# A change to a kernel

A Trainium2 kernel in raw Bass. Each change is traced through the code before it is run; then its result is given, and at the end why.

## The inputs

From the reference program:

~~~python
kernel_name = 'mk_hybrid_d2_jaxref_r8_3f3c28'
~~~

The reference program's inputs, by name, type and shape:

~~~text
L0_attn_a_x: float32 [4, 1024, 128]
L0_attn_a_W_in: float32 [128, 128]
L0_attn_a_b_in: float32 [128]
L0_attn_a_log_A: float32 [16, 8]
L0_attn_a_B_p: float32 [16, 8]
L0_attn_a_C_p: float32 [16, 8]
L0_attn_a_W_out: float32 [128, 128]
L0_attn_a_b_out: float32 [128]
L0_attn_a_gamma: float32 [128]
L0_attn_a_beta: float32 [128]
L0_attn_b_Wq: float32 [128, 128]
L0_attn_b_bq: float32 [128]
L0_attn_b_Wk: float32 [128, 128]
L0_attn_b_bk: float32 [128]
L0_attn_b_Wv: float32 [128, 128]
L0_attn_b_bv: float32 [128]
L0_ffn_gate: float32 [128, 8]
L0_ffn_experts_w1: float32 [8, 128, 512]
L0_ffn_experts_w2: float32 [8, 512, 128]
L0_ffn_experts_w3: float32 [8, 128, 512]
L1_attn_a_Wq: float32 [128, 128]
L1_attn_a_bq: float32 [128]
L1_attn_a_Wk: float32 [128, 128]
L1_attn_a_bk: float32 [128]
L1_attn_a_Wv: float32 [128, 128]
L1_attn_a_bv: float32 [128]
L1_attn_a_Wp: float32 [128, 128]
L1_attn_a_bp: float32 [128]
L1_attn_a_rel_bias_table: float32 [32, 16]
L1_attn_b_w_qkv: float32 [128, 3072]
L1_attn_b_w_out: float32 [1024, 128]
L1_attn_b_ln_g: float32 [128]
L1_attn_b_ln_b: float32 [128]
L1_attn_b_mem_beta: float32 [1, 16, 1, 1]
L1_ffn_w_router: float32 [128, 4]
L1_ffn_w_v: float32 [4, 128, 1024]
L1_ffn_w_proj: float32 [4, 512, 128]
~~~

## The kernel

This version passes the check below. Parts that the changes do not touch are left out, as marked.

~~~python
from contextlib import ExitStack
import concourse.bass as bass
from concourse import mybir
F32 = mybir.dt.float32
U32 = mybir.dt.uint32
I32 = mybir.dt.int32
ALU = mybir.AluOpType
ACT = mybir.ActivationFunctionType
AX_X = mybir.AxisListType.X
P = 128
BATCH, SEQ = 4, 1024
NT = BATCH * SEQ // P
CT = 4
CHUNK = CT * P
NC_ = NT // CT
EPS = 1e-5
class Scope:
    def __init__(self, nc, ctx, prefix):
        self.nc, self.ctx, self.prefix, self.sems = nc, ctx, prefix, []
    def sb(self, name, shape, dt=F32):
        return self.ctx.enter_context(self.nc.sbuf_tensor(f"{self.prefix}_{name}", shape, dt))
    def ps(self, name, shape, dt=F32):
        return self.ctx.enter_context(self.nc.psum_tensor(f"{self.prefix}_{name}", shape, dt))
    def sem(self, name):
        self.sems.append(self.nc.alloc_semaphore(f"{self.prefix}_{name}"))
        return self.sems[-1]
# ... lines 27 to 29 left out
class Chain:
    def __init__(self, eng, sem, base=0):
        self.eng, self.sem, self.base, self.n = eng, sem, base, 0
    def mark(self, ins):
        self.n += 1
        return ins.then_inc(self.sem, 1)
    def wait(self):
        hold(self.eng, self.sem, self.base + self.n)
    def link(self, ins):
        self.mark(ins)
        self.wait()
# ... lines 41 to 45 left out
def bl(ap, n):
    return ap.unsqueeze(2).to_broadcast([ap.shape[0], ap.shape[1], n])
def tile_of(t, n):
    return t[:, bass.ds(n, 1), :].rearrange("p a d -> p (a d)")
def some(k):
    return not isinstance(k, int) or k > 0
def load_and_constants(nc, g, x):
    with ExitStack() as ctx:
# ... lines 54 to 57 left out
        with nc.Block() as block:
            @block.sync
            def _(sp):
                xs = x.rearrange("b (n p) d -> p (b n) d", p=P)
                for c in range(NC_):
                    sp.dma_start(g.X[:, CT * c:CT * c + CT, :], xs[:, CT * c:CT * c + CT, :]).then_inc(x_loaded, 16)
                g.load_weights(sp)
            @block.gpsimd
            def _(pool):
                nc.gpsimd.memset(g.ident[:], 0.0).then_inc(zeroed, 1)
                nc.gpsimd.memset(g.eps[:], EPS)
                nc.gpsimd.memset(g.ones[:], 1.0)
                nc.gpsimd.iota(g.iota8[:], pattern=[[1, 8]], base=0, channel_multiplier=0,
                               allow_small_or_imprecise_dtypes=True)
                pool.wait_ge(zeroed, 1)
                nc.gpsimd.affine_select(out=g.ident[:], in_=g.ident[:], compare_op=ALU.not_equal, fill=1.0,
                                        base=0, pattern=[[-1, P]], channel_multiplier=1)
            @block.vector
            def _(dve):
                dve.wait_ge(x_loaded, 16 * NC_)
                for n in range(NT):
                    last = nc.vector.bn_stats(raw[:, n, :], g.X[:, n, :])
                last.then_inc(stats_done, 1)
                dve.wait_ge(stats_done, 1)
                for n in range(NT):
                    nc.vector.bn_aggr(g.MV[:, n, :], raw[:, n, :])
# ... lines 84 to 90 left out
        self.std_ready, self.rs_ready = s.sem("std_ready"), s.sem("rs_ready")
# ... lines 92 to 106 left out
        last = nc.vector.bn_stats(raw[:, k, :], tile_of(g.X, c * CT + k))
    ch.link(last)
    for k in range(CT):
        last = nc.vector.bn_aggr(g.mv4[:, k, :], raw[:, k, :])
    ch.link(last)
    return nc.vector.tensor_copy(g.MV[:, bass.ds(c * CT, CT), :], g.mv4[:])
def ssm_layer(nc, g, w_in_t, b_in, log_a, b_p, c_p, w_out_t, b_out, gamma, beta):
    with ExitStack() as ctx:
# ... lines 115 to 129 left out
        setup, chain, e_ready = s.sem("setup"), s.sem("chain"), s.sem("e_ready")
        consts_ready = s.sem("consts_ready")
        xn_ready, xn_turned, xt_ready = s.sem("xn_ready"), s.sem("xn_turned"), s.sem("xt_ready")
        h_ready, bh_ready, y_ready, o_ready = s.sem("h_ready"), s.sem("bh_ready"), s.sem("y_ready"), s.sem("o_ready")
        mv_ready, so_ready, o_used = s.sem("mv_ready"), s.sem("so_ready"), s.sem("o_used")
        STEPS = 8
        with nc.Block() as block:
            @block.sync
            def _(sp):
                for dst, src in ((win[:], w_in_t), (wout[:], w_out_t),
                                 (cols[:, 0:1], b_in.rearrange("(p a) -> p a", a=1)),
                                 (cols[:, 1:2], log_a.rearrange("h (d a) -> (h d) a", a=1)),
                                 (cols[:, 2:3], b_p.rearrange("h (d a) -> (h d) a", a=1)),
                                 (cols[:, 3:4], c_p.rearrange("h (d a) -> (h d) a", a=1)),
                                 (rows[:, 0, :], gamma.partition_broadcast(P)),
                                 (rows[:, 1, :], beta.partition_broadcast(P))):
                    sp.dma_start(dst, src).then_inc(loaded, 16)
                for k in range(CT):
                    sp.dma_start(bo4[:, k, :], b_out.rearrange("(a n) -> a n", a=1)).then_inc(loaded, 16)
            @block.scalar
            def _(act):
                norm.act_std(act)
                act.wait_ge(loaded, 16 * 12)
                nc.scalar.activation(cols[:, 6:7], cols[:, 1:2], ACT.Exp).then_inc(e_ready, 1)
                act.wait_ge(consts_ready, 1)
                def incoming(c):
                    act.wait_ge(xn_turned, c + 1)
                    nc.scalar.activation(xt[:], ps_t[:], ACT.Copy).then_inc(xt_ready, 1)
                    act.wait_ge(h_ready, c + 1)
                    act.wait_ge(y_ready, c + 1)
                    nc.scalar.activation(bh[:], ps_h[:], ACT.Identity, bias=cols[:, 5:6], scale=cols[:, 2:3]).then_inc(bh_ready, 1)
                def outgoing(c):
                    act.wait_ge(mv_ready, c + 1)
                    nc.scalar.activation(so[:], mv[:, :, 1], ACT.Sqrt, bias=g.eps[:, 0:1]).then_inc(so_ready, 1)
                incoming(0)
                with act.Fori(1, NC_) as c:
                    incoming(c)
                    outgoing(c - 1)
                outgoing(NC_ - 1)
            @block.tensor
            def _(pe):
                pe.wait_ge(consts_ready, 1)
                with pe.Fori(0, NC_ // 2) as i:
                    for u in range(2):
                        c = i * 2 + u
                        pe.wait_ge(xn_ready, c + 1)
                        for k in range(CT):
                            last = nc.tensor.transpose(ps_t[:, k * P:k * P + P], norm.xn[:, k, :], g.ident[:])
                        last.then_inc(xn_turned, 1)
                        pe.wait_ge(xt_ready, c + 1)
                        pe.wait_ge(y_ready, c + 1)
                        nc.tensor.matmul(ps_h[:], win[:], xt[:], start=True, stop=True).then_inc(h_ready, 1)
                        pe.wait_ge(y_ready, c + 2)
                        pe.wait_ge(o_used, c + 1)
                        nc.tensor.matmul(ps_o[:].rearrange("p a b -> p (a b)"), g.ones[0:1, :], bo4[:].rearrange("p a b -> p (a b)"), start=True, stop=False, skip_group_check=True)
                        for k in range(CT):
                            last = nc.tensor.matmul(ps_o[:, k, :], y[:, u, k * P:k * P + P], woc[:], start=False, stop=True, skip_group_check=True)
                        last.then_inc(o_ready, 1)
            @block.vector
            def _(dve):
# ... lines 190 to 204 left out
                def outgoing(c):
# ... lines 206 to 221 left out
                    xc = g.X[:, bass.ds(c * CT, CT), :]
# ... lines 223 to 225 left out
                norm.dve_rows(0).then_inc(xn_ready, 1)
                scan(0, 0)
                with dve.Fori(0, NC_ // 2 - 1) as i:
                    for u in range(2):
                        c = i * 2 + (u + 1)
                        norm.dve_rows(c).then_inc(xn_ready, 1)
                        outgoing(c - 1)
                        scan(c, 1 - u)
                norm.dve_rows(NC_ - 1).then_inc(xn_ready, 1)
                outgoing(NC_ - 2)
# ... lines 236 to 248 stand in the diff
        s = Scope(nc, ctx, name)
        std, rstd = s.sb("std", [P, NT]), s.sb("rstd", [P, NT])
        xn = s.sb("xn", [P, NT, P])
        xt = s.sb("xt", [P, 4, CHUNK])
        lg = s.sb("logits", [P, NT, E])
# ... lines 254 to 260 stand in the diff
        keep, upto, rank = s.sb("keep", [P, E, NT]), s.sb("upto", [P, E, NT]), s.sb("rank", [P, E, NT])
        place = s.sb("place", [P, top, NT, E])
# ... lines 263 to 275 stand in the diff
        xs, xst = s.sb("xs", [P, XS, P]), s.sb("xst", [P, 2, P])
        sg, hid = s.sb("sg", [P, 2, CHUNK]), s.sb("hid", [P, 2, CHUNK])
        up_w = s.sb("up_w", [P, WS, 2 * CHUNK])
        ys = s.sb("ys", [P, YS, P])
        got = s.sb("got", [P, top, NT, P])
        raw = s.sb("raw", [P, NT, 6])
        xn_rows = nc.dram_tensor(f"{name}_x", (NT * P, P), F32).ap()
        y_rows = nc.dram_tensor(f"{name}_y", (K * P + SLOTS * P, P), F32).ap()
# ... lines 284 to 300 stand in the diff
            @block.sync
            def _(sp):
                rows = xn_rows.rearrange("(p n) d -> p n d", n=NT)
# ... lines 304 to 323 stand in the diff
                nc.gpsimd.memset(later[:], -1.0).then_inc(S["made"], 1)
                nc.gpsimd.memset(keep[:], 1.0).then_inc(S["made"], 1)
                nc.gpsimd.memset(ones_bf[:], 1.0).then_inc(S["made"], 1)
                pool.wait_ge(S["made"], 3)
                nc.gpsimd.affine_select(out=later[:], in_=later[:], compare_op=ALU.is_ge, fill=0.0,
# ... lines 329 to 344 stand in the diff
                    if n >= XS:
                        pool.wait_ge(S["x_turned"], n - XS + 1)
                    nc.gpsimd.indirect_dma_start(out=xs[:, n % XS, :], out_offset=None, in_=xn_rows[:, :],
                                                 in_offset=bass.IndirectOffsetOnAxis(ap=token_at[:, n:n + 1], axis=0)).then_inc(xs_loaded[n % XS], 16)
                def scatter(n):
                    pool.wait_ge(S["y_copied"], n + 1)
# ... lines 351 to 354 left out
                pool.wait_ge(S["place_ready"], 1)
# ... lines 356 to 359 left out
                for c in range(NC_):
                    if pool_adds(c):
                        if top == 2:
                            pool.wait_ge(S["first_added"], c + 1)
                            pool.wait_ge(S["weighted"], c + 1)
                        else:
                            pool.wait_ge(y_loaded[c], top * 16)
                        xc = g.X[:, c * CT:c * CT + CT, :]
                        nc.gpsimd.tensor_tensor(xc, xc, got[:, top - 1, c * CT:c * CT + CT, :], ALU.add).then_inc(S["x_ready"], 1)
            @block.scalar
            def _(act):
                nc.scalar.activation(std[:], g.MV[:, :, 1], ACT.Sqrt, bias=g.eps[:, 0:1]).then_inc(S["std_ready"], 1)
                act.wait_ge(S["made"], MADE)
                nc.scalar.activation(later_bf[:], later[:], ACT.Copy).then_inc(S["later_ready"], 1)
                for c in range(NC_):
                    act.wait_ge(S["xn_turned"], c + 1)
                    if c >= 4:
                        act.wait_ge(S["lg_ready"], c - 3)
                    nc.scalar.activation(xt[:, c % 4, :], ps[:, c % 4, :], ACT.Copy).then_inc(S["xt_ready"], 1)
# ... lines 379 to 384 stand in the diff
                def silu(n):
                    act.wait_ge(S["g_ready"], n + 1)
# ... lines 387 to 398 stand in the diff
                        for t in range(c * CT, c * CT + CT):
                            last = nc.scalar.activation(got[:, 1, t, :], got[:, 1, t, :], ACT.Copy, scale=w_all[:, 1, t:t + 1])
                        last.then_inc(S["weighted"], 1)
            @block.tensor
            def _(pe):
                def turn(c):
                    pe.wait_ge(S["xn_ready"], c + 1)
                    if c >= 4:
                        pe.wait_ge(S["xt_ready"], c - 3)
                    for k in range(CT):
                        last = nc.tensor.transpose(ps[:, c % 4, k * P:k * P + P], xn[:, c * CT + k, :], g.ident[:])
                    last.then_inc(S["xn_turned"], 1)
                def logits(c):
                    pe.wait_ge(S["xt_ready"], c + 1)
                    for k in range(CT):
                        last = nc.tensor.matmul(ps_l[:, c * CT + k, :], xt[:, c % 4, k * P:k * P + P], gate_w[:], start=True, stop=True)
                    last.then_inc(S["lg_ready"], 1)
                pe.wait_ge(g.weights_loaded, weights)
                turn(0)
                turn(1)
                for c in range(2, NC_):
                    turn(c)
                    logits(c - 2)
                logits(NC_ - 2)
                logits(NC_ - 1)
# ... lines 424 to 436 stand in the diff
                        pe.wait_ge(S["xst_ready"], n)
                    nc.tensor.transpose(ps[:, 4, 0:P], xs[:, n % XS, :], g.ident[:]).then_inc(S["x_turned"], 1)
                def expert_of(n):
                    return nc.values_load(table_e[0:1, n:n + 1], engines=(mybir.EngineType.PE,), min_val=0, max_val=E - 1,
                                          skip_runtime_bounds_check_because="table_e counts the experts that end before a slot and is cut at E - 1 by VectorE")
# ... lines 442 to 445 left out
                def rows(n, e):
                    pe.wait_ge(S["hid_ready"], n + 1)
                    if n:
                        pe.wait_ge(S["y_copied"], n)
                    for j in range(IB):
                        last = nc.tensor.matmul(ps[:, 5, 0:P], hid[:, n % 2, j * P:j * P + P], down(e, j), start=(j == 0), stop=(j == IB - 1))
                    last.then_inc(S["y_ready"], 1)
                pe.wait_ge(S["table_ready"], 1)
                turn_rows(0)
                turn_rows(1)
                e, before = expert_of(0), None
                for n in range(SLOTS):
# ... lines 458 to 464 stand in the diff
                    up(n, CHUNK, 2 + n % 2).then_inc(S["u_ready"], 1)
                    after = expert_of(n + 1) if n + 1 < SLOTS else None
                    if n + 2 < SLOTS:
# ... lines 468 to 470 left out
                    before, e = e, after
                rows(SLOTS - 1, before)
            @block.vector
            def _(dve):
                ch = Chain(dve, S["chain"])
                dve.wait_ge(S["std_ready"], 1)
                ch.link(nc.vector.reciprocal(rstd[:], std[:]))
                for c in range(NC_):
                    for t in range(c * CT, c * CT + CT):
# ... lines 480 to 491 stand in the diff
                    if r:
                        ch.link(nc.vector.scalar_tensor_tensor(lg[:], hot[:, 0], -3.0e38, ps_l, ALU.mult, ALU.add))
                    ch.link(nc.vector.tensor_reduce(best[:, r], here, AX_X, ALU.max))
                    ch.link(nc.vector.tensor_tensor(is_best[:], here, bl(best[:, r], E), ALU.is_equal))
# ... lines 496 to 507 stand in the diff
                total = upto[:, :, NT - 1]
                ch.link(nc.vector.tensor_scalar(tiles[:], total, 63.5, 1.0 / P, ALU.add, ALU.mult))
# ... lines 510 to 514 left out
                ch.link(nc.vector.scalar_tensor_tensor(rank[:], bl(start[:], NT), float(P), rank[:], ALU.mult, ALU.add))
                for r in range(top):
                    last = nc.vector.tensor_tensor(place[:, r], hot[:, r], rank[:].rearrange("p e t -> p t e"), ALU.mult)
                ch.link(last)
# ... lines 519 to 546 stand in the diff
                    ch.link(nc.vector.reciprocal(w_all[:, 0, :], wsum[:]))
                    ch.link(nc.vector.tensor_tensor(w_all[:, 1, :], w_all[:, 0, :], ex[:], ALU.mult))
                def hidden(n):
                    dve.wait_ge(S["silu_ready"], n + 1)
                    dve.wait_ge(S["u_ready"], n + 1)
                    if n >= 2:
                        dve.wait_ge(S["y_ready"], n - 1)
                    nc.vector.tensor_tensor(hid[:, n % 2, :], sg[:, n % 2, :], ps[:, 2 + n % 2, :], ALU.mult).then_inc(S["hid_ready"], 1)
                def rows(n):
                    dve.wait_ge(S["y_ready"], n + 1)
                    if n >= YS:
                        dve.wait_ge(y_stored[n % YS], n // YS * 16)
                    nc.vector.tensor_copy(ys[:, n % YS, :], ps[:, 5, 0:P]).then_inc(S["y_copied"], 1)
# ... lines 560 to 564 left out
                def fold(c):
                    dve.wait_ge(y_loaded[c], top * 16)
                    if top == 2:
                        for t in range(c * CT, c * CT + CT):
                            last = nc.vector.scalar_tensor_tensor(g.X[:, t, :], got[:, 0, t, :], w_all[:, 0, t:t + 1], g.X[:, t, :], ALU.mult, ALU.add)
# ... lines 570 to 581 stand in the diff
                    for t in range(c * CT, c * CT + CT):
                        nc.vector.bn_aggr(g.MV[:, t, :], raw[:, t, :])
# ... lines 584 to 591 stand in the diff
    LM = 64
    RUN = SEQ // LM
    PER = P // RUN
    WIN = LM - PER
    with ExitStack() as ctx:
# ... lines 597 to 602 left out
        nmx, sums, rs = s.sb("nmx", [P, TB, 2]), s.sb("sums", [P, TB, 2]), s.sb("rs", [P, TB, 2])
        eq, ek = s.sb("eq", [P, 4, P]), s.sb("ek", [P, 4, P])
        kk, k3 = s.sb("kk", [P, 4, P]), s.sb("k3", [P, 4, P])
        bias = s.sb("bias", [P, 3 * P])
# ... lines 607 to 611 left out
        loaded, made, chain, spread = (s.sem(n) for n in ("loaded", "made", "chain", "spread"))
        xn_ready, turned, copied = s.sem("xn_ready"), s.sem("turned"), s.sem("copied")
# ... lines 614 to 616 left out
        o_ready, x_added = s.sem("o_ready"), s.sem("x_added")
# ... lines 618 to 620 left out
        with nc.Block() as block:
            @block.sync
            def _(sp):
                for i, (m, b) in enumerate(((wq, bq), (wk, bk), (wv, bv))):
                    sp.dma_start(w[:, i, :], m).then_inc(loaded, 16)
                    sp.dma_start(brow[:, i, :], b.rearrange("(a n) -> a n", a=1)).then_inc(loaded, 16)
            @block.gpsimd
            def _(pool):
                nc.gpsimd.memset(avg[:], 1.0 / RUN).then_inc(made, 1)
                pool.wait_ge(made, 1)
                nc.gpsimd.affine_select(out=avg[:], in_=avg[:], compare_op=ALU.is_ge, fill=0.0, base=RUN * WIN,
                                        pattern=[[-RUN, WIN + LM]], channel_multiplier=1).then_inc(made, 1)
                pool.wait_ge(made, 2)
                nc.gpsimd.affine_select(out=avg[:], in_=avg[:], compare_op=ALU.is_ge, fill=0.0, base=RUN - 1 - RUN * WIN,
                                        pattern=[[RUN, WIN + LM]], channel_multiplier=-1).then_inc(made, 1)
            @block.scalar
            def _(act):
# ... lines 638 to 662 left out
            def _(pe):
# ... lines 664 to 716 left out
            def _(dve):
# ... lines 718 to 773 left out
def causal_layer(nc, g, wq, bq, wk, bk, wv, bv, wp, bp, table, wq_sw, bq_sw, wk_sw, bk_sw, rope, onehot):
    H, D = 16, 8
    TB = SEQ // P
    NP = 3
# ... lines 778 to 785 left out
    BF = mybir.dt.bfloat16
    blocks = [(q4, kt) for q4 in range(2) for kt in range(4 * q4 + 4)]
    NB = len(blocks)
    NS = NB * G4
    ROWS = G4 * TB
    QUOTA = [2, 2, 2, 3, 4, 4, 4, 3, 2, 2, 2, 2]
    LAG = 3
# ... lines 793 to 877 left out
    with ExitStack() as ctx:
# ... lines 879 to 907 left out
        ps = s.ps("ps", [P, 8, 512])
        dram_bias = nc.dram_tensor("scratch_bias", (2, H, 384), F32).ap()
        dram_toeplitz = nc.dram_tensor("scratch_toeplitz", (2, H, P, W2), F32).ap()
        dram_piece = nc.dram_tensor("scratch_piece", (2, 2, NP, D, H, SEQ), BF).ap()
        table_loaded, loaded, bias_made, bias_stored, bias_loaded = (s.sem(n) for n in ("table_loaded", "loaded", "bias_made", "bias_stored", "bias_loaded"))
        bias1, bias_rest1, bias2, bias_split, ident_ready = (s.sem(n) for n in ("bias1", "bias_rest1", "bias2", "bias_split", "ident_ready"))
        wide_made, std_ready, rs_ready = s.sem("wide_made"), s.sem("std_ready"), s.sem("rs_ready")
        filled, zeroed = s.sem("filled"), s.sem("zeroed")
        chain = s.sem("chain")
        xn_ready, xt_ready = s.sem("xn_ready"), s.sem("xt_ready")
# ... lines 918 to 925 left out
        y_copied, yy_ready, oT_ready, x_added = (s.sem(n) for n in ("y_copied", "yy_ready", "oT_ready", "x_added"))
# ... lines 927 to 981 left out
            def _(pool):
                nc.gpsimd.memset(zero_row, 0.0).then_inc(filled, 1)
                pool.wait_ge(filled, 1)
                nc.gpsimd.memset(table_sb[32:33, :], 1.0).then_inc(filled, 1)
                for k in range(3):
                    pool.wait_ge(filled, 2 + k)
                    nc.gpsimd.memset(stacks[64:KM, k, 1], 1.0).then_inc(filled, 1)
                pool.wait_ge(filled, 5)
                nc.gpsimd.memset(vp[:, :, :, :, D:D + 1], 1.0).then_inc(filled, 1)
                pool.wait_ge(filled, 6)
                nc.gpsimd.memset(m_far[:], NEG).then_inc(filled, 1)
# ... lines 993 to 1254 left out
def memory_layer(nc, g, wq, wq_sw, wk, wk_sw, wv, w_out, ln_g, ln_b, mem_beta, rope):
    H, D, SEG = 16, 64, 32
    W = SEQ // SEG
    QH = 4
    NQ = H // QH
    PB = QH // 2
    SCALE = D ** -0.5
    E1 = D + 1
    PR, NU, SC = 0, PB * E1, 2 * PB * E1
    N = W * NQ
    with ExitStack() as ctx:
# ... lines 1266 to 1268 left out
        wv_s = s.sb("wv", [P, H * D])
# ... lines 1270 to 1273 left out
        gate = s.sb("gate", [P, 3, H])
# ... lines 1275 to 1283 left out
        s1 = s.sb("s1", [P, QH, SEG])
# ... lines 1285 to 1292 left out
        ps = s.ps("ps", [P, 8, 512])
# ... lines 1294 to 1301 left out
        S = {n: s.sem(n) for n in names}
# ... lines 1303 to 1333 left out
        with nc.Block() as block:
            @block.sync
            def _(sp):
                for i, m in enumerate((wq, wq_sw, wk, wk_sw)):
                    sp.dma_start(w4[:, i], m.rearrange("d (n f) -> d n f", f=P)).then_inc(S["loaded"], 16)
                sp.dma_start(wv_s[:], wv).then_inc(S["loaded"], 16)
                sp.dma_start(wo[:], w_out.rearrange("(n f) d -> f n d", f=P)).then_inc(S["loaded"], 16)
                sp.dma_start(lncol[:, 0:1], ln_g.rearrange("(p a) -> p a", a=1)).then_inc(S["loaded"], 16)
                sp.dma_start(lncol[:, 1:2], ln_b.rearrange("(p a) -> p a", a=1)).then_inc(S["loaded"], 16)
                sp.dma_start(cs[:], rope).then_inc(S["loaded"], 16)
                sp.dma_start(gate[:, 0, :], mem_beta.rearrange("a h b c -> (a h b c)").partition_broadcast(P)).then_inc(S["loaded"], 16)
# ... lines 1345 to 1421 left out
            def _(pe):
# ... lines 1423 to 1452 left out
                def learn(j):
# ... lines 1454 to 1464 left out
                    for blk in range(PB):
                        for parity in range(2):
                            half = slice(D * parity, D * parity + D)
                            for b in range(BATCH):
                                tok = slice(SEG * b, SEG * b + SEG)
# ... lines 1470 to 1516 left out
            def _(dve):
# ... lines 1518 to 1560 left out
                    nc.vector.tensor_tensor(pairs(uu[:, r, :, 0:D]), sorted_heads(values_of(j)), pairs(u1[:]), ALU.subtract).then_inc(S["u_ready"], 1)
# ... lines 1562 to 1604 left out
def build(nc, a, out):
    with ExitStack() as ctx:
        s = Scope(nc, ctx, "g")
        g = Globals()
        g.X = s.sb("x", [P, NT, P])
        g.MV, g.mv4 = s.sb("mv", [P, NT, 2]), s.sb("mv4", [P, CT, 2])
        g.ident, g.ones = s.sb("ident", [P, P]), s.sb("ones", [P, P])
        g.eps, g.iota8 = s.sb("eps", [P, 1]), s.sb("iota8", [P, 8])
        g.stored = s.sem("stored")
# ... lines 1614 to 1646 stand in the diff
            lambda: landmark_layer(nc, g, *(a["L0_attn_b_" + n] for n in ("Wq", "bq", "Wk", "bk", "Wv", "bv"))),
            lambda: l0_experts("ffn1"),
# ... lines 1649 to 1655 stand in the diff
                first_weights.close()
# ... lines 1657 to 1667 stand in the diff
    T, D = 1024, 8
    inv = (1.0 / 10000.0 ** (np.arange(0, D, 2, dtype=np.float32) / D)).astype(np.float32)
    ang = (np.arange(T, dtype=np.float32)[None, :] * inv[:, None]).astype(np.float32)
# ... lines 1671 to 1720 left out
~~~

## The check

Each version is built for the chip and then run in the instruction-level simulator with its race detector on. The run must end, and the outputs must be finite and agree with the reference within bounds. A version can fail by a data race, a semaphore race, a deadlock, NaN or inf, wrong values, a read of memory that it has not written, or a refusal by the build. The simulator fills memory that was never written with NaN and refuses most reads of bytes that still belong to an earlier tile. The race detector takes semaphore waits and drains, with what follows from them, as order. Queue order serves between TensorE's matmuls and transposes, except in the row-tile case below; on another engine it does not order a compute instruction's write after an earlier compute instruction's read, whatever the distance. It also counts as data races, when nothing orders them, two engines on one PSUM bank and 32-partition quadrant, reads included; two matmuls from different row tiles of one tiling mode into one bank and quadrant; and two Pool instructions in which different Q7 cores both read or both write the same 16 partitions, the cores being counted from each operand's start partition. A wait on an engine's compute instruction covers its earlier compute instructions. Most reads of SBUF or PSUM bytes last written under another tensor's name are refused, padding included.

## Change 1, to the kernel above

~~~diff
--- before.py
+++ after.py
@@ -236,13 +236,15 @@
                 scan(NC_ - 1, 1)
                 outgoing(NC_ - 1)
         s.clear()
-def expert_layer(nc, g, name, experts, top, weights, gate_w, up_of, down):
-    BF = mybir.dt.bfloat16
+def expert_layer(nc, g, name, experts, top, weights, gate_w, up_of, down, result=None):
+    BF, HF = mybir.dt.bfloat16, mybir.dt.float16
     IB = 4
     E = experts
     K = top * NT
     SLOTS = K + E
     HALF = 12582912.0
+    TOKENS = NT * P
+    MID = TOKENS // 2
     GROUPS = K // CT
     XS, YS, WS = 6, 4, 3
     with ExitStack() as ctx:
@@ -254,7 +256,7 @@
         best, is_best = s.sb("best", [P, 2, NT]), s.sb("is_best", [P, NT, E])
         first = s.sb("first", [P, NT])
         hot = s.sb("hot", [P, 2, NT, E])
-        hots = s.sb("hots", [P, E, NT], BF)
+        hots = s.sb("hots", [P, NT, E], BF)
         w_all, ex, wsum = s.sb("w_all", [P, 2, NT]), s.sb("ex", [P, NT]), s.sb("wsum", [P, NT])
         countdown = s.sb("countdown", [P, E])
         later, later_bf, ones_bf = s.sb("later", [P, P]), s.sb("later_bf", [P, P], BF), s.sb("ones_bf", [P, P], BF)
@@ -263,13 +265,14 @@
         tiles, done, start = s.sb("tiles", [P, E]), s.sb("done", [P, E]), s.sb("start", [P, E])
         dest, tile_no, row_no = s.sb("dest", [P, top, NT]), s.sb("tile_no", [P, top, NT]), s.sb("row_no", [P, top, NT])
         col_id, slot_id = s.sb("col_id", [P, P]), s.sb("slot_id", [P, SLOTS])
-        col_bf, slot_bf = s.sb("col_bf", [P, P], BF), s.sb("slot_bf", [P, SLOTS], BF)
-        p1, rp, ratio = s.sb("p1", [P, 1]), s.sb("rp", [P, 1]), s.sb("ratio", [P, K])
+        slot_hf = s.sb("slot_hf", [P, SLOTS], HF)
+        upper, code = s.sb("upper", [P, 1]), s.sb("code", [P, NT])
+        steps = s.sb("steps", [P, P])
         spare_row = s.sb("spare_row", [P, SLOTS])
-        oh_row = s.sb("oh_row", [P, K, P], BF)
-        oh_ab = s.sb("oh_ab", [P, K, 2, SLOTS], BF)
-        sums = s.sb("sums", [P, 2, SLOTS])
-        late, tok, yrow, spare = (s.sb(n, [P, SLOTS]) for n in ("late", "tok", "yrow", "spare"))
+        signs = s.sb("signs", [P, K, P], HF)
+        coded = s.sb("coded", [P, K, SLOTS], HF)
+        sums, codes = s.sb("sums", [P, top, SLOTS]), s.sb("codes", [P, top, SLOTS])
+        held, past_mid, tok, second, spare = (s.sb(n, [P, SLOTS]) for n in ("held", "past_mid", "tok", "second", "spare"))
         token_at, result_at = s.sb("token_at", [P, SLOTS], U32), s.sb("result_at", [P, SLOTS], U32)
         past, slot_e = s.sb("past", [1, SLOTS, E]), s.sb("slot_e", [1, SLOTS])
         table_e = s.sb("table_e", [1, SLOTS], I32)
@@ -284,17 +287,16 @@
         ps = s.ps("ps", [P, 8, 512])
         ps_l = ps[:, 6, 0:NT * E].rearrange("p (t e) -> p t e", e=E)
         ps_rank, ps_count = (ps[:, 7, i * NT * E:(i + 1) * NT * E].rearrange("p (e t) -> p e t", e=E) for i in range(2))
-        names = ("std_ready", "made", "later_ready", "ids_ready", "chain", "xn_ready", "xn_stored", "xn_turned", "xt_ready",
-                 "lg_ready", "hots_ready", "ranks_ready", "gap_ready", "ex_ready", "oh_ready", "oha_ready", "oh_summed", "table_ready", "place_ready",
-                 "x_turned", "xst_ready", "g_ready", "u_ready", "silu_ready", "hid_ready", "y_ready", "y_copied",
-                 "first_added", "weighted", "x_ready")
+        ps_sums, ps_codes = (ps[:, b, 0:top * SLOTS].rearrange("p (r n) -> p r n", r=top) for b in (6, 7))
+        names = ("std_ready", "made", "steps_made", "later_ready", "ids_ready", "chain", "xn_ready", "xn_stored", "xn_turned", "xt_ready",
+                 "lg_ready", "hots_ready", "ranks_ready", "gap_ready", "ex_ready", "tiles_ready", "signs_ready", "coded_ready", "summed", "sums_ready", "codes_ready", "experts_ready", "table_ready", "place_ready",
+                 "up_copied", "x_turned", "xst_ready", "g_ready", "u_ready", "silu_ready", "hid_ready", "y_ready", "y_copied",
+                 "first_added", "weighted", "x_ready", "x_added")
         S = {n: s.sem(n) for n in names}
         xs_loaded = [s.sem(f"xs_loaded{k}") for k in range(XS)]
-        up_loaded = [s.sem(f"up_loaded{k}") for k in range(WS)]
         y_stored = [s.sem(f"y_stored{k}") for k in range(YS)]
         y_loaded = [s.sem(f"y_loaded{c}") for c in range(NC_)]
-        MADE = 11
-        up_loads = len(up_of(up_w[:, 0, :], 0))
+        MADE = 14
         def pool_adds(c):
             return top == 2 or c % 2 == 1
         with nc.Block() as block:
@@ -304,20 +306,20 @@
                 for c in range(NC_):
                     sp.wait_ge(S["xn_ready"], c + 1)
                     sp.dma_start(rows[:, c * CT:c * CT + CT, :], xn[:, c * CT:c * CT + CT, :]).then_inc(S["xn_stored"], 16)
-                sp.wait_ge(S["table_ready"], 1)
-                for n in range(SLOTS):
-                    e = nc.values_load(table_e[0:1, n:n + 1], engines=(mybir.EngineType.SP,), min_val=0, max_val=E - 1,
-                                       skip_runtime_bounds_check_because="table_e counts the experts that end before a slot and is cut at E - 1 by VectorE")
-                    if n >= WS:
-                        sp.wait_ge(S["u_ready"], n - WS + 1)
-                    for dst, src in up_of(up_w[:, n % WS, :], e):
-                        sp.dma_start(dst, src).then_inc(up_loaded[n % WS], 16)
                 for k in range(YS):
                     sp.wait_ge(y_stored[k], len(range(k, SLOTS, YS)) * 16)
-                results = y_rows[0:K * P, :].rearrange("(p r n) d -> p r n d", r=top, n=NT)
+                results = y_rows[0:K * P, :].rearrange("(r p n) d -> p r n d", r=top, n=NT)
                 for c in range(NC_):
                     for r in range(top):
                         sp.dma_start(got[:, r, c * CT:c * CT + CT, :], results[:, r, c * CT:c * CT + CT, :]).then_inc(y_loaded[c], 16)
+                if result is not None:
+                    for c in range(NC_):
+                        if pool_adds(c):
+                            sp.wait_ge(S["x_ready"], c + 1 if top == 2 else c // 2 + 1)
+                        else:
+                            sp.wait_ge(S["x_added"], c // 2 + 1)
+                        sp.dma_start(result[:, c * CT:c * CT + CT, :], g.X[:, c * CT:c * CT + CT, :]).then_inc(g.stored, 16)
+                    sp.wait_ge(g.stored, NC_ * 16)
             @block.gpsimd
             def _(pool):
                 approx = dict(allow_small_or_imprecise_dtypes=True)
@@ -329,16 +331,21 @@
                                         base=0, pattern=[[-1, P]], channel_multiplier=1).then_inc(S["made"], 1)
                 nc.gpsimd.memset(keep[:, :, 0:1], 0.0).then_inc(S["made"], 1)
                 nc.gpsimd.iota(countdown[:], pattern=[[-1, E]], base=E, channel_multiplier=0, **approx).then_inc(S["made"], 1)
-                nc.gpsimd.iota(col_id[:], pattern=[[1, P]], base=0, channel_multiplier=0, **approx).then_inc(S["made"], 1)
+                nc.gpsimd.iota(col_id[:], pattern=[[1, P]], base=-P // 2, channel_multiplier=0, **approx).then_inc(S["made"], 1)
                 nc.gpsimd.iota(slot_id[:], pattern=[[1, SLOTS]], base=0, channel_multiplier=0, **approx).then_inc(S["made"], 1)
-                nc.gpsimd.iota(p1[:], pattern=[[0, 1]], base=1, channel_multiplier=1, **approx).then_inc(S["made"], 1)
-                nc.gpsimd.iota(ratio[:], pattern=[[1, K]], base=1, channel_multiplier=0, **approx).then_inc(S["made"], 1)
-                nc.gpsimd.iota(spare_row[:], pattern=[[P, SLOTS]], base=K * P, channel_multiplier=1, **approx).then_inc(S["made"], 1)
-                pool.wait_ge(S["ids_ready"], 1)
-                for i in range(GROUPS):
-                    group = slice(i * CT, i * CT + CT)
-                    pool.wait_ge(S["oh_ready"], i + 1)
-                    nc.gpsimd.tensor_tensor(oh_ab[:, group, 1, :], oh_ab[:, group, 0, :], bl(ratio[:, group], SLOTS), ALU.mult).then_inc(S["oha_ready"], 1)
+                nc.gpsimd.iota(code[:], pattern=[[1, NT]], base=-MID, channel_multiplier=NT, **approx).then_inc(S["made"], 1)
+                nc.gpsimd.iota(spare_row[:], pattern=[[P, SLOTS]], base=K * P - MID, channel_multiplier=1, **approx).then_inc(S["made"], 1)
+                nc.gpsimd.memset(upper[:], 0.0).then_inc(S["made"], 1)
+                nc.gpsimd.memset(steps[:], 0.0).then_inc(S["made"], 1)
+                pool.wait_ge(S["made"], 12)
+                nc.gpsimd.memset(upper[P // 2:P, :], 1.0).then_inc(S["made"], 1)
+                pool.wait_ge(S["made"], 13)
+                for n, (fill, base) in enumerate(((0.5, 0), (-0.5, -1), (0.5, P - 1))):
+                    steps_made = nc.gpsimd.affine_select(out=steps[:], in_=steps[:], compare_op=ALU.not_equal, fill=fill,
+                                                         base=base, pattern=[[-1, P]], channel_multiplier=1)
+                    steps_made.then_inc(S["steps_made"], 1)
+                    pool.wait_ge(S["steps_made"], n + 1)
+                pool.sem_inc(S["made"], 1)
                 pool.wait_ge(S["xn_stored"], NC_ * 16)
                 pool.wait_ge(S["table_ready"], 1)
                 def gather(n):
@@ -379,6 +386,10 @@
                 if top == 2:
                     act.wait_ge(S["gap_ready"], 1)
                     nc.scalar.activation(ex[:], wsum[:], ACT.Exp).then_inc(S["ex_ready"], 1)
+                act.wait_ge(S["tiles_ready"], 1)
+                row_all = row_no[:].rearrange("p r t -> p (r t)")
+                for k in range(K):
+                    nc.scalar.activation(signs[:, k, :], col_id[:], ACT.Sign, scale=-1.0, bias=row_all[:, k:k + 1]).then_inc(S["signs_ready"], 1)
                 def turned_rows(n):
                     act.wait_ge(S["x_turned"], n + 1)
                     nc.scalar.activation(xst[:, n % 2, :], ps[:, 4, 0:P], ACT.Copy).then_inc(S["xst_ready"], 1)
@@ -387,12 +398,22 @@
                     if n >= 2:
                         act.wait_ge(S["hid_ready"], n - 1)
                     nc.scalar.activation(sg[:, n % 2, :], ps[:, n % 2, :], ACT.Silu).then_inc(S["silu_ready"], 1)
+                def up_weights(n):
+                    e = nc.values_load(table_e[0:1, n:n + 1], engines=(mybir.EngineType.Activation,), min_val=0, max_val=E - 1,
+                                       skip_runtime_bounds_check_because="table_e counts the experts that end before a slot and is cut at E - 1 by VectorE")
+                    if n >= WS:
+                        act.wait_ge(S["u_ready"], n - WS + 1)
+                    nc.scalar.activation(up_w[:, n % WS, :], up_of(e), ACT.Copy).then_inc(S["up_copied"], 1)
+                act.wait_ge(S["experts_ready"], 1)
+                up_weights(0)
+                up_weights(1)
                 turned_rows(0)
                 turned_rows(1)
                 for n in range(SLOTS):
                     silu(n)
                     if n + 2 < SLOTS:
                         turned_rows(n + 2)
+                        up_weights(n + 2)
                 if top == 2:
                     for c in range(NC_):
                         act.wait_ge(y_loaded[c], top * 16)
@@ -424,13 +445,15 @@
                 pe.wait_ge(S["later_ready"], 1)
                 pe.wait_ge(S["made"], MADE)
                 pe.wait_ge(S["hots_ready"], 1)
-                nc.tensor.matmul(ps[:, 7, NT * E:2 * NT * E], ones_bf[:], hots[:].rearrange("p e t -> p (e t)"), start=True, stop=True)
-                nc.tensor.matmul(ps[:, 7, 0:NT * E], later_bf[:], hots[:].rearrange("p e t -> p (e t)"), start=True, stop=True).then_inc(S["ranks_ready"], 1)
-                for i in range(GROUPS):
-                    pe.wait_ge(S["oha_ready"], i + 1)
-                    for k in range(i * CT, i * CT + CT):
-                        last = nc.tensor.matmul(ps[:, 6, 0:2 * SLOTS], oh_row[:, k, :], oh_ab[:, k].rearrange("p a n -> p (a n)"), start=(k == 0), stop=(k == K - 1))
-                last.then_inc(S["oh_summed"], 1)
+                nc.tensor.matmul(ps[:, 7, NT * E:2 * NT * E], ones_bf[:], hots[:].rearrange("p t e -> p e t"), start=True, stop=True)
+                nc.tensor.matmul(ps[:, 7, 0:NT * E], later_bf[:], hots[:].rearrange("p t e -> p e t"), start=True, stop=True).then_inc(S["ranks_ready"], 1)
+                for k in range(K):
+                    pe.wait_ge(S["signs_ready"], k + 1)
+                    pe.wait_ge(S["coded_ready"], k + 1)
+                    last = nc.tensor.matmul(ps_sums[:, k // NT, :], signs[:, k, :], coded[:, k, :], start=(k % NT == 0), stop=(k % NT == NT - 1))
+                last.then_inc(S["summed"], 1)
+                pe.wait_ge(S["sums_ready"], 1)
+                nc.tensor.matmul(ps[:, 7, 0:top * SLOTS], steps[:], sums[:].rearrange("p r n -> p (r n)"), start=True, stop=True).then_inc(S["codes_ready"], 1)
                 def turn_rows(n):
                     pe.wait_ge(xs_loaded[n % XS], (n // XS + 1) * 16)
                     if n:
@@ -458,7 +481,7 @@
                     pe.wait_ge(S["xst_ready"], n + 1)
                     if n >= 2:
                         pe.wait_ge(S["silu_ready"], n - 1)
-                    pe.wait_ge(up_loaded[n % WS], (n // WS + 1) * up_loads * 16)
+                    pe.wait_ge(S["up_copied"], n + 1)
                     up(n, 0, n % 2).then_inc(S["g_ready"], 1)
                     if n >= 2:
                         pe.wait_ge(S["hid_ready"], n - 1)
@@ -480,12 +503,8 @@
                         last = nc.vector.tensor_scalar(xn[:, t, :], g.X[:, t, :], g.MV[:, t, 0:1], rstd[:, t:t + 1], ALU.subtract, ALU.mult)
                     last.then_inc(S["xn_ready"], 1)
                 dve.wait_ge(S["made"], MADE)
-                nc.vector.tensor_scalar(col_bf[:], col_id[:], -63.5, None, ALU.add)
-                nc.vector.tensor_copy(slot_bf[:], slot_id[:])
-                ch.link(nc.vector.reciprocal(rp[:], p1[:]))
-                ch.mark(nc.vector.tensor_scalar(ratio[:], ratio[:], rp[:, 0:1], None, ALU.mult))
-                ch.wait()
-                dve.sem_inc(S["ids_ready"], 1)
+                nc.vector.tensor_copy(slot_hf[:], slot_id[:])
+                ch.link(nc.vector.tensor_scalar(code[:], code[:], upper[:, 0:1], None, ALU.add))
                 dve.wait_ge(S["lg_ready"], NC_)
                 for r in range(top):
                     here = lg[:] if r else ps_l
@@ -496,12 +515,11 @@
                     ch.link(nc.vector.tensor_tensor(is_best[:], is_best[:], bc(countdown[:], NT), ALU.mult))
                     ch.link(nc.vector.tensor_reduce(first[:], is_best[:], AX_X, ALU.max))
                     ch.link(nc.vector.tensor_tensor(hot[:, r], bc(countdown[:], NT), bl(first[:], E), ALU.is_equal))
-                by_expert = hots[:].rearrange("p e t -> p t e")
                 if top == 2:
-                    nc.vector.tensor_tensor(by_expert, hot[:, 0], hot[:, 1], ALU.add).then_inc(S["hots_ready"], 1)
+                    nc.vector.tensor_tensor(hots[:], hot[:, 0], hot[:, 1], ALU.add).then_inc(S["hots_ready"], 1)
                     nc.vector.tensor_tensor(wsum[:], best[:, 1], best[:, 0], ALU.subtract).then_inc(S["gap_ready"], 1)
                 else:
-                    nc.vector.tensor_copy(by_expert, hot[:, 0]).then_inc(S["hots_ready"], 1)
+                    nc.vector.tensor_copy(hots[:], hot[:, 0]).then_inc(S["hots_ready"], 1)
                 flat = lambda ap: ap.rearrange("p e t -> p (e t)")
                 dve.wait_ge(S["ranks_ready"], 1)
                 ch.link(nc.vector.tensor_tensor_scan(flat(upto[:]), flat(keep[:]), flat(ps_count), 0.0, ALU.mult, ALU.add))
@@ -519,28 +537,29 @@
                 ch.link(nc.vector.tensor_reduce(dest[:], place[:], AX_X, ALU.add))
                 ch.link(nc.vector.tensor_scalar(tile_no[:], dest[:], 1.0 / P, HALF, ALU.mult, ALU.add))
                 ch.link(nc.vector.tensor_scalar(tile_no[:], tile_no[:], HALF, None, ALU.subtract))
-                ch.link(nc.vector.scalar_tensor_tensor(row_no[:], tile_no[:], -float(P), dest[:], ALU.mult, ALU.add))
-                tile_all, row_all = (t[:].rearrange("p r t -> p (r t)") for t in (tile_no, row_no))
-                for i in range(GROUPS):
-                    for k in range(i * CT, i * CT + CT):
-                        nc.vector.tensor_scalar(oh_ab[:, k, 0, :], slot_bf[:], tile_all[:, k:k + 1], p1[:, 0:1], ALU.is_equal, ALU.mult)
-                        last = nc.vector.tensor_scalar(oh_row[:, k, :], col_bf[:], row_all[:, k:k + 1], None, ALU.is_equal)
-                    last.then_inc(S["oh_ready"], 1)
+                nc.vector.scalar_tensor_tensor(row_no[:], tile_no[:], -float(P), dest[:], ALU.mult, ALU.add).then_inc(S["tiles_ready"], 1)
+                tile_all = tile_no[:].rearrange("p r t -> p (r t)")
+                for k in range(K):
+                    nc.vector.tensor_scalar(coded[:, k, :], slot_hf[:], tile_all[:, k:k + 1], code[:, k % NT:k % NT + 1], ALU.is_equal, ALU.mult).then_inc(S["coded_ready"], 1)
                 ch.link(nc.vector.tensor_tensor(past[:], bl(slot_id[0:1, :], E), bc(done[0:1], SLOTS), ALU.is_ge))
                 ch.link(nc.vector.tensor_reduce(slot_e[:], past[:], AX_X, ALU.add))
-                ch.link(nc.vector.tensor_scalar(table_e[:], slot_e[:], float(E - 1), None, ALU.min))
-                dve.wait_ge(S["oh_summed"], 1)
-                ch.link(nc.vector.tensor_copy(sums[:], ps[:, 6, 0:2 * SLOTS].rearrange("p (a n) -> p a n", a=2)))
+                nc.vector.tensor_scalar(table_e[:], slot_e[:], float(E - 1), None, ALU.min).then_inc(S["experts_ready"], 1)
+                dve.wait_ge(S["summed"], 1)
+                nc.vector.tensor_copy(sums[:], ps_sums).then_inc(S["sums_ready"], 1)
+                dve.wait_ge(S["codes_ready"], 1)
+                ch.link(nc.vector.tensor_copy(codes[:], ps_codes))
                 if top == 2:
-                    nc.vector.tensor_scalar(late[:], sums[:, 1], NT + 0.5, -float(NT), ALU.is_ge, ALU.mult)
-                ch.link(nc.vector.scalar_tensor_tensor(tok[:], sums[:, 0], float(NT), sums[:, 1], ALU.mult, ALU.add))
+                    ch.link(nc.vector.tensor_tensor(held[:], codes[:, 0], codes[:, 1], ALU.add))
+                else:
+                    ch.link(nc.vector.tensor_copy(held[:], codes[:, 0]))
+                ch.link(nc.vector.tensor_scalar(past_mid[:], held[:], 0.0, -1.0, ALU.is_gt, ALU.mult))
+                ch.link(nc.vector.scalar_tensor_tensor(tok[:], held[:], float(MID), past_mid[:], ALU.add, ALU.add))
+                nc.vector.tensor_copy(token_at[:], tok[:]).then_inc(S["table_ready"], 1)
+                ch.link(nc.vector.scalar_tensor_tensor(spare[:], held[:], 0.0, spare_row[:], ALU.is_equal, ALU.mult))
                 if top == 2:
-                    ch.link(nc.vector.tensor_tensor(tok[:], tok[:], late[:], ALU.add))
-                nc.vector.tensor_scalar(token_at[:], tok[:], -float(NT + 1), 0.0, ALU.add, ALU.max).then_inc(S["table_ready"], 1)
-                nc.vector.scalar_tensor_tensor(spare[:], sums[:, 1], 0.0, spare_row[:], ALU.is_equal, ALU.mult)
-                ch.link(nc.vector.scalar_tensor_tensor(yrow[:], sums[:, 0], float(K), sums[:, 1], ALU.mult, ALU.add))
-                ch.link(nc.vector.tensor_scalar(yrow[:], yrow[:], -float(K + 1), None, ALU.add))
-                nc.vector.tensor_tensor(result_at[:], yrow[:], spare[:], ALU.max).then_inc(S["place_ready"], 1)
+                    ch.link(nc.vector.tensor_scalar(second[:], codes[:, 1], 0.0, float(TOKENS), ALU.not_equal, ALU.mult))
+                    ch.link(nc.vector.tensor_tensor(tok[:], tok[:], second[:], ALU.add))
+                nc.vector.tensor_tensor(result_at[:], tok[:], spare[:], ALU.add).then_inc(S["place_ready"], 1)
                 if top == 2:
                     dve.wait_ge(S["ex_ready"], 1)
                     ch.link(nc.vector.tensor_scalar_add(wsum[:], ex[:], 1.0))
@@ -570,12 +589,12 @@
                         last.then_inc(S["first_added"], 1)
                     elif not pool_adds(c):
                         xc = g.X[:, c * CT:c * CT + CT, :]
-                        ch.mark(nc.vector.tensor_tensor(xc, xc, got[:, 0, c * CT:c * CT + CT, :], ALU.add))
+                        nc.vector.tensor_tensor(xc, xc, got[:, 0, c * CT:c * CT + CT, :], ALU.add).then_inc(S["x_added"], 1)
                 def measure(c):
                     if pool_adds(c):
                         dve.wait_ge(S["x_ready"], c + 1 if top == 2 else c // 2 + 1)
                     else:
-                        ch.wait()
+                        dve.wait_ge(S["x_added"], c // 2 + 1)
                     for t in range(c * CT, c * CT + CT):
                         last = nc.vector.bn_stats(raw[:, t, :], g.X[:, t, :])
                     ch.link(last)
@@ -584,8 +603,10 @@
                 fold(0)
                 for c in range(1, NC_):
                     fold(c)
-                    measure(c - 1)
-                measure(NC_ - 1)
+                    if result is None:
+                        measure(c - 1)
+                if result is None:
+                    measure(NC_ - 1)
         s.clear()
 def landmark_layer(nc, g, wq, bq, wk, bk, wv, bv):
     TB = SEQ // P
@@ -1614,33 +1635,32 @@
         E0, E1 = a["L0_ffn_gate"].shape[1], a["L1_ffn_w_router"].shape[1]
         first_weights, later_weights = ctx.enter_context(ExitStack()), ctx.enter_context(ExitStack())
         s0 = Scope(nc, first_weights, "w0")
-        w2 = s0.sb("w2", [P, E0, 4, P])
+        w13, w2 = s0.sb("w13", [P, E0, 1024]), s0.sb("w2", [P, E0, 4, P])
         gate = s0.sb("gate", [P, E0])
         g.weights_loaded = s.sem("weights_loaded")
         def load_weights(sp):
-            for dst, src in ((gate[:], a["L0_ffn_gate"]), (w2[:], a["L0_ffn_experts_w2"].rearrange("e (b i) h -> i e b h", i=P))):
+            for dst, src in ((gate[:], a["L0_ffn_gate"]), (w13[:, :, 0:512], a["L0_ffn_experts_w1"].rearrange("e h i -> h e i")),
+                             (w13[:, :, 512:1024], a["L0_ffn_experts_w3"].rearrange("e h i -> h e i")),
+                             (w2[:], a["L0_ffn_experts_w2"].rearrange("e (b i) h -> i e b h", i=P))):
                 sp.dma_start(dst, src).then_inc(g.weights_loaded, 16)
         g.load_weights = load_weights
         later = {}
         def load_later_weights():
             s1 = Scope(nc, later_weights, "w1")
-            wp, router = (s1.sb(n, sh) for n, sh in (("wproj", [P, E1, 4, P]), ("router", [P, E1])))
-            later.update(wp=wp, router=router)
+            wv, wp, router = (s1.sb(n, sh) for n, sh in (("wv", [P, E1, 1024]), ("wproj", [P, E1, 4, P]), ("router", [P, E1])))
+            later.update(wv=wv, wp=wp, router=router)
             with nc.Block() as block:
                 @block.sync
                 def _(sp):
-                    for dst, src in ((router[:], a["L1_ffn_w_router"]), (wp[:], a["L1_ffn_w_proj"].rearrange("e (b i) d -> i e b d", i=P))):
+                    for dst, src in ((router[:], a["L1_ffn_w_router"]), (wv[:], a["L1_ffn_w_v"].rearrange("e d h -> d e h")),
+                                     (wp[:], a["L1_ffn_w_proj"].rearrange("e (b i) d -> i e b d", i=P))):
                         sp.dma_start(dst, src).then_inc(g.weights_loaded, 16)
         load_and_constants(nc, g, a["L0_attn_a_x"])
         def l0_experts(name):
-            def up_of(buf, e):
-                return [(buf[:, i * 512:i * 512 + 512], a["L0_ffn_experts_" + n][bass.ds(e, 1)].rearrange("e h i -> h (e i)")) for i, n in enumerate(("w1", "w3"))]
-            expert_layer(nc, g, name, E0, 2, 16 * 2, gate, up_of, lambda e, j: tile_of(w2[:, :, j, :], e))
-        def l1_experts(name):
-            wp, router = later["wp"], later["router"]
-            def up_of(buf, e):
-                return [(buf, a["L1_ffn_w_v"][bass.ds(e, 1)].rearrange("e d h -> d (e h)"))]
-            expert_layer(nc, g, name, E1, 1, 16 * 4, router, up_of, lambda e, j: tile_of(wp[:, :, j, :], e))
+            expert_layer(nc, g, name, E0, 2, 16 * 4, gate, lambda e: tile_of(w13, e), lambda e, j: tile_of(w2[:, :, j, :], e))
+        def l1_experts(name, result=None):
+            wv, wp, router = later["wv"], later["wp"], later["router"]
+            expert_layer(nc, g, name, E1, 1, 16 * 7, router, lambda e: tile_of(wv, e), lambda e, j: tile_of(wp[:, :, j, :], e), result)
         layers = [
             lambda: ssm_layer(nc, g, *(a["L0_attn_a_" + n] for n in ("W_in", "b_in", "log_A", "B_p", "C_p", "W_out", "b_out", "gamma", "beta"))),
             lambda: l0_experts("ffn0"),
@@ -1649,7 +1669,7 @@
             lambda: causal_layer(nc, g, *(a["L1_attn_a_" + n] for n in ("Wq", "bq", "Wk", "bk", "Wv", "bv", "Wp", "bp", "rel_bias_table", "Wq_swapped", "bq_swapped", "Wk_swapped", "bk_swapped")), a["rope_a"], a["buckets"]),
             lambda: l1_experts("ffn2"),
             lambda: memory_layer(nc, g, a["wq_halves"], a["wq_swapped"], a["wk_halves"], a["wk_swapped"], a["wv"], *(a["L1_attn_b_" + n] for n in ("w_out", "ln_g", "ln_b", "mem_beta")), a["rope_b"]),
-            lambda: l1_experts("ffn3"),
+            lambda: l1_experts("ffn3", out.rearrange("b (n p) d -> p (b n) d", p=P)),
         ]
         for n in range(len(layers)):
             if n == 4:
@@ -1657,11 +1677,6 @@
                 load_later_weights()
             layers[n]()
         later_weights.close()
-        with nc.Block() as block:
-            @block.sync
-            def _(sp):
-                sp.dma_start(out.rearrange("b (n p) d -> p (b n) d", p=P), g.X[:]).then_inc(g.stored, 16)
-                sp.wait_ge(g.stored, 16)
 def shape_constants():
     import math
     import numpy as np
~~~

### Trace

1. The hunks in order:
- Signature: gains `result=None`; adds `TOKENS`, `MID`.
- Buffers: `hots` becomes [P,NT,E]; adds `slot_hf`, `upper`, `code`, `steps`, `signs`, `coded`, `codes`, `held` and others; drops `oh_row`, `oh_ab`, `ratio`, `p1`.
- PSUM: `ps_sums` in bank 6, `ps_codes` in bank 7. Semaphores: `up_loaded` goes, several are added, `MADE` = 14.
- SP: the `up_w` loads go; `results` is laid out `(r p n)`; the output is stored per chunk.
- Pool: new iotas, `upper`, `steps`, and a `sem_inc`.
- ACT: Sign activations and `up_weights`.
- PE: strided `hots`, one fp16 matmul per k, and the `steps` matmul.
- DVE: code arithmetic, tables, `x_added`; `measure` becomes conditional.
- build: resident `w13` and `wv`, load counts 4 and 7, and the final store block removed.

2. `MADE`. Pool increments: later, keep, ones_bf make 3; affine_select 4; keep column 5; countdown 6; col_id 7; slot_id 8; code 9; spare_row 10; upper 11; steps 12. `wait_ge(S["made"], 12)` is therefore met by all of them. The memset of `upper[P // 2:P, :]` makes 13, and `sem_inc` makes 14. The count agrees with `MADE = 14`.

3. Does the half-height memset put different Q7 cores on one 16-partition group? Its operand starts at partition 64, so core 0 would serve 64-79, which core 4 serves in a full-height instruction. Every earlier Pool instruction is covered by the wait for 12, and `pool.wait_ge(S["made"], 13)` stands before the next. The three in-place affine_selects are separated by `steps_made` waits of 1, 2, 3, the last before `sem_inc`. Closed.

4. `steps` values. The condition is base + p - c. Base 0 gives 0.5 on the diagonal; base -1 gives -0.5 at p = c+1; base 127 gives 0.5 at p = 0, c = 127. As stationary operand, out[m] = 0.5(s[m] - s[m+1]) for m < 127, and out[127] = 0.5(s[127] + s[0]).

5. Signs. `base=-P // 2` is -64, so `col_id` runs from -64 to 63. The removed code compared `row_no` with `col_id - 63.5`, so `row_no` lies in -63.5..63.5. Can Sign return 0? Half-integers minus integers never vanish. With q = row + 63.5, the sign is +1 for m <= q and -1 above. The difference in step 4 is 1 only at m = q. At m = 127 a token with q < 127 gives -1 + 1 = 0, and q = 127 gives 1.

6. Codes and precision. `code` is -2048 + 32p + t, plus 1 for p >= 64: -2048..-1 and 1..2048. Every such integer is exact in fp16, as are the slot ids. One slot sums at most 128 codes, under 2^18, exact in fp32, and half of a difference stays exact. `held` is then one code, or 0 for an empty row.

7. Tables. held = -2048 gives token 0; -1 gives 2047; 1 gives 1+2048-1 = 2048; 2048 gives 4095. This matches `(p n)` rows of `xn_rows`. Empty gives 2048, a legal gather row. For `result_at`, an empty row adds spare_row = K*P - 2048 + 128n + p to 2048, so it lands at K*P or above. With top 2, the second choice adds 4096, matching `(r p n)`. For top 1, K*P = 4096 and used rows end at 4095. All are in bounds.

8. DVE hazards. `tok` is rewritten after `token_at` reads it. Between them stand the linked `spare` and `second`, whose waits cover the earlier copy. `row_no` is not linked, but DVE does not read it afterwards; ACT waits for `tiles_ready`. `code` is updated in place and linked before `coded`. `table_e` is complete before `experts_ready`; PE's `table_ready` is later on the same engine.

9. Bank 6: does PE overwrite logits that DVE still reads? PE first waits for `coded_ready` 1, after every DVE read of `ps_l`. For k = 0..31, then 32..63, each run starts a group. The start at k = 32 clears bits of the bank, and the Trainium skill's PSUM page says data stays; group 0 is already finished, so nothing is lost. DVE reads only after `summed`. Bank 7: the `steps` matmul waits for `sums_ready`, later than the reads of `ps_rank` and `ps_count`. No PE/DVE overlap on one bank.

10. The strided `hots` operand: rhs is [P,E,NT] with innermost step E, out is a flat 256 columns. Element order is (e t), as `ps_rank` expects. The ranks of the two access patterns differ. Whether the builder's matmul wants equal shapes is not settled by printed lines; the Trainium skill does not say. The operand itself fits step and count pairs along a partition. A residual doubt stays.

11. `up_weights` on ACT. Who orders the read of `w13` after its DMA? ACT has waited for `xn_turned`, incremented by PE after `pe.wait_ge(g.weights_loaded, weights)`. First loads: four DMAs, 64 = 16*4; with the later three, 112 = 16*7. Only full totals are waited for. Shapes: `tile_of(w13, e)` is [P,1024], equal to `up_w[:, n % WS, :]`.

12. Reuse and progress. Slot 3 waits for `u_ready` 1, slot 0's last read of buffer 0. ACT iteration n issues `up_weights(n + 2)`, needing `u_ready` n, meaning PE finished slot n-1. PE slot n+1 needs `up_copied` n+2, given in ACT iteration n-1. The prologue gives 0 and 1, and iteration SLOTS-3 gives the last. At the start, ACT issues all signs before waiting for `experts_ready`, which DVE raises without `summed`. PE gets signs and coded, then DVE makes `table_ready`, and Pool gathers. No cycle.

13. Tail. Top 1: even c on DVE raise `x_added` to c//2+1; odd c on Pool raise `x_ready` to c//2+1. SP waits for exactly those per chunk, and for `g.stored` 128 only once. `measure` is skipped in that layer, and nothing writes X after. In other layers, `measure` waits for the same counts.

14. Removed waits. `ids_ready`, `oh_ready`, `oha_ready`, `oh_summed` and `up_loaded` have neither waits nor increments left. The semaphores number 37+6+4+8 = 55 against 51 before.

15. Space. The width of bank 7 requires 2*NT*E <= 512, so E <= 8. With E = 8, `w13` adds 32 KiB beside 16 KiB for `w2`. The top 2 layer holds X 16, xn 16, xt 8, got 32, signs 16, coded 9, up_w 12, sg and hid 8, and about 25 of smaller tiles: about 142, plus 48, near 190 of 208 KiB. For the landmark, causal and memory layers, the allocations are partly left out, so no total forms.

16. Forecast. Nothing printed fails. The riskiest new access is ACT's read of `w13`, closed by `act.wait_ge(S["xn_turned"], c + 1)` behind PE's weight wait. The remaining doubts are a build refusal: space in the unseen layers with up to 32 KiB more resident, and the matmul shape of step 10. A pass is expected.

Verdict before the run: it passes the check (chance of passing: 77 in 100).

### Result

The version passed the check. It also gave the right result on a Trainium2 chip.

## Why change 1 passed

A near version failed with a data race:

~~~text
RaceCondition: Serialization hazard (Pool instruction with Q7 core 0 writing SBUF partitions 64-79 then Pool instruction with Q7 core 4 writing SBUF partitions 64-79): the earlier instruction is Pool instruction #23 and engine Pool is only synchronized with Pool instructions through #22 when the current instruction issues; two Q7 cores both reading, or both writing, the same 16 SBUF partitions at the same time can corrupt data and hang the Pool engine (seen on trn2 hardware). Make the Pool engine wait for the earlier instruction's completion before it issues the current one.
Earlier instruction:
[cut]
~~~

From that version to this one:

~~~diff
--- before.py
+++ after.py
@@ -340,4 +340,5 @@
                 pool.wait_ge(S["made"], 12)
                 nc.gpsimd.memset(upper[P // 2:P, :], 1.0).then_inc(S["made"], 1)
+                pool.wait_ge(S["made"], 13)
                 for n, (fill, base) in enumerate(((0.5, 0), (-0.5, -1), (0.5, P - 1))):
                     steps_made = nc.gpsimd.affine_select(out=steps[:], in_=steps[:], compare_op=ALU.not_equal, fill=fill,
~~~

The most delicate place is Pool's set-up of `upper` and `steps`. `nc.gpsimd.memset(upper[P // 2:P, :], 1.0)` starts at partition 64, so its core 0 writes partitions 64-79. The next Pool instruction, an `affine_select` over all of `steps[:]`, starts at partition 0, so its core 4 writes the same partitions. The two tiles differ, so this is no data dependency. The clash is between cores on one group of 16 partitions.

The message states the rule that no two Q7 cores may write, or read, the same 16 partitions unordered; that the cores are counted from the operand's start partition is stated under The check. The Trainium skill's GPSIMD page adds that consecutive Pool instructions are no barrier between cores.

`pool.wait_ge(S["made"], 13)` provides the order. Twelve increments precede the memset, which makes the thirteenth. The wait for 12 protects the memset from the full-height writes before it. In the near version only the second wait is missing, and its message names exactly such a pair: core 0 and then core 4 writing 64-79, with Pool synchronized only through the instruction before. Likely #23 is that memset, as the message's operand text is cut. The later `steps_made` waits keep the three in-place selects ordered.

The trace in hindsight. The forecast was right. Step 3 decided it: it asked whether the half-height memset puts different cores on one group, and closed this with the waits for 12 and 13, the second being the line that the near version lacks. Recounted: 12 increments before the memset and 14 in all; 55 semaphores against 51; final store count 8 * 16 = 128; large tiles 117 KiB, with 25 and 48 making 190. The pass settles the open doubt of step 10, the unequal ranks of the strided `hots` operand and its output, and the space doubt of step 15, whose totals for other layers rested on left-out lines. Step 15's E = 8 was the largest width bank 7 allows.

To carry over. When a Pool instruction that starts at a partition other than 0 is added among full-height ones, check for a completion wait on both sides of it, even where the tiles differ, because its Q7 cores are counted from its own start partition.
